# A change to a kernel

A Trainium2 kernel in raw Bass for eight cores. Each change is traced through the code before it is run; then its result is given, and at the end why.

## The inputs

From the reference program:

~~~python
kernel_name = 'mk_macaron_d2_jaxref_r8_dd94d2'
~~~

The reference program's inputs, by name, type and shape, before any split over the cores:

~~~text
L0_attn_x_bld: float32 [16, 512, 128]
L0_attn_Wq: float32 [128, 16, 64]
L0_attn_Wkv_down: float32 [128, 32]
L0_attn_Wk_up: float32 [32, 16, 64]
L0_attn_Wv_up: float32 [32, 16, 64]
L0_attn_Wout: float32 [16, 64, 128]
L0_ffn_gate_w: float32 [128, 8]
L0_ffn_gate_b: float32 [8]
L0_ffn_expert_w: float32 [8, 128, 128]
L0_ffn_expert_b: float32 [8, 128]
L1_attn_w_qkv: float32 [128, 3072]
L1_attn_w_out: float32 [1024, 128]
L1_attn_b_out: float32 [128]
L1_attn_w_th: float32 [16, 16]
L1_ffn_prototypes: float32 [32, 128]
L1_ffn_B: float32 [32, 16, 128]
L1_ffn_A: float32 [32, 128, 16]
L1_ffn_bias: float32 [32, 128]
L1_ffn_temp: float32 []
~~~

## The kernel

This version passes the check below. Parts that the changes do not touch are left out, as marked.

~~~python
import concourse.bass as bass
from concourse import mybir
from contextlib import ExitStack
F32 = mybir.dt.float32
BF16 = mybir.dt.bfloat16
F32R = mybir.dt.float32r
ALU = mybir.AluOpType
ACT = mybir.ActivationFunctionType
AX = mybir.AxisListType
P = 128
CORES = 8
NB, L, D = 16 // CORES, 512, 128
NT = L // P
H, HD = 16, 64
HG = 4
NG = H // HG
NC = H // 2
NE = 8
LD = 32
NPROTO, RANK = 32, 16
# ... lines 21 to 34 left out
        self.sem, self.per = nc.alloc_semaphore(name), per
    def at(self, use, k=None):
        return use * self.per + (self.per if k is None else k)
class Chain(Signal):
    def begin(self, use):
        self.count = use * self.per
    def step(self):
        self.count += 1
        return self.count
class Side:
# ... lines 45 to 47 left out
    def start(self, plan, slots):
        assert not self.plan
        self.plan, self.length, self.slots, self.slot = list(plan), len(plan), slots, 0
# ... lines 51 to 54 left out
    def tick(self, n=1):
        self.slot += n
        self.run_to(max(0, self.length - self.length * self.slot // self.slots))
    def finish(self):
        self.run_to(0)
# ... lines 60 to 119 left out
        self.norm = Norm(nc, sb, m, "moe")
# ... lines 121 to 128 left out
        self.xnT = sb("moe_xnT", [P, L])
# ... lines 130 to 134 left out
        self.parts, self.pairs, self.summed, self.done = s("parts", NT), s("pairs_summed", NT), s("parts_summed", NT), s("x_added", NT)
# ... lines 136 to 140 left out
        nc, m, norm = self.nc, self.m, self.norm
# ... lines 142 to 233 left out
        def tick(use, b, t):
            if t == 1:
                self.norm.pool_rstd(pool, use)
            elif t in (13, 15, 17, 19):
                k = (t - 13) // 2
                q = k % 2
                pool.wait_ge(self.parts.sem, self.parts.at(use, k + 1))
                nc.gpsimd.tensor_tensor(self.sum2[:, q], self.part[:, q, 0:2], self.part[:, q, 2:4], ALU.add).then_inc(self.pairs.sem, 1)
                pool.wait_ge(self.pairs.sem, self.pairs.at(use, k + 1))
                if k >= 2:
                    pool.wait_ge(self.done.sem, self.done.at(use, k - 1))
                nc.gpsimd.tensor_tensor(self.total[:, q], self.sum2[:, q, 0], self.sum2[:, q, 1], ALU.add).then_inc(self.summed.sem, 1)
        return tick
    def tensor(self, pe):
        nc, m, norm = self.nc, self.m, self.norm
# ... lines 249 to 280 left out
class Proto:
# ... lines 282 to 285 left out
        self.norm = Norm(nc, sb, m, "proto")
# ... lines 287 to 296 left out
        self.xnT = sb("proto_xnT", [P, L])
# ... lines 298 to 302 left out
        self.o, self.done = s("up"), s("x_added")
# ... lines 304 to 309 left out
    def vector(self, dve):
        nc, m, norm = self.nc, self.m, self.norm
        d2, eq, key, first, second, small, top, near = self.d2, self.eq, self.key, self.first, self.second, self.small, self.top, self.near
        def smallest(value, onehot, at, done):
# ... lines 314 to 321 left out
            dve.wait_ge(top.sem, top.step())
            nc.vector.tensor_tensor(onehot, key[:, :, :], bc(kmax, 2, NPROTO), ALU.is_equal).then_inc(done.sem, 1)
# ... lines 324 to 329 left out
        def tick(use, b, t):
            if t == 0:
                if use:
                    dve.wait_ge(self.done.sem, self.done.at(use - 1))
# ... lines 334 to 337 left out
            elif t == 6:
                near.begin(use)
                dve.wait_ge(self.cross.sem, self.cross.at(use))
                nc.vector.scalar_tensor_tensor(d2[:, :, :], m.side[1][:, 0:P].rearrange("p (k n) -> p k n", n=NPROTO),
                                               -2.0, bc(m.proto_sq[:, :], 1, NT), ALU.mult, ALU.add).then_inc(near.sem, 1)
                dve.wait_ge(near.sem, near.step())
                dve.wait_ge(self.sq.sem, self.sq.at(use))
                nc.vector.tensor_tensor(d2[:, :, :], d2[:, :, :], bc(self.x2[:, :], 2, NPROTO), ALU.add).then_inc(near.sem, 1)
                dve.wait_ge(near.sem, near.step())
                nc.vector.tensor_scalar(d2[:, :, :], d2[:, :, :], 0.0, None, ALU.max).then_inc(near.sem, 1)
                dve.wait_ge(near.sem, near.step())
            elif t == 7:
                top.begin(use)
                smallest(d2[:, :, :], first[:, :, :], 0, top)
                dve.wait_ge(top.sem, top.step())
                nc.vector.scalar_tensor_tensor(self.rest[:, :, :], first[:, :, :], BIG, d2[:, :, :], ALU.mult, ALU.add).then_inc(top.sem, 1)
                dve.wait_ge(top.sem, top.step())
            elif t == 8:
                smallest(self.rest[:, :, :], second[:, :, :], 2, self.pair_done)
            elif t == 10:
                dve.wait_ge(self.dist_done.sem, self.dist_done.at(use))
                nc.vector.tensor_tensor(small[:, 4, :], self.dist[:, 1, :], self.dist[:, 0, :], ALU.subtract).then_inc(self.gap.sem, 1)
            elif t == 12:
                dve.wait_ge(self.pair_done.sem, self.pair_done.at(use))
                dve.wait_ge(self.e_done.sem, self.e_done.at(use))
                nc.vector.tensor_scalar(small[:, 6, :], small[:, 5, :], 1.0, None, ALU.add).then_inc(top.sem, 1)
                dve.wait_ge(top.sem, top.step())
                nc.vector.reciprocal(small[:, 7, :], small[:, 6, :]).then_inc(top.sem, 1)
                dve.wait_ge(top.sem, top.step())
# ... lines 367 to 369 left out
                dve.wait_ge(top.sem, top.step())
# ... lines 371 to 373 left out
                dve.wait_ge(top.sem, top.step())
                nc.vector.tensor_tensor(self.w[:, :, :], first[:, :, :], second[:, :, :], ALU.add).then_inc(self.w_done.sem, 1)
# ... lines 376 to 378 left out
            elif t == 24:
                dve.wait_ge(self.o.sem, self.o.at(use))
                xb = m.x[:, b * NT:(b + 1) * NT, :]
                nc.vector.tensor_tensor(xb, xb, m.side[0].rearrange("p (k o) -> p k o", o=D), ALU.add).then_inc(self.done.sem, 1)
        return tick
    def scalar(self, act):
        nc, m = self.nc, self.m
        def tick(use, b, t):
# ... lines 387 to 394 left out
            elif t == 11:
                act.wait_ge(self.gap.sem, self.gap.at(use))
                nc.scalar.activation(self.small[:, 5, :], self.small[:, 4, :], ACT.Exp, scale=m.neg_inv_t[:, 0:1]).then_inc(self.e_done.sem, 1)
            elif t == 14:
                act.wait_ge(self.wt_ps.sem, self.wt_ps.at(use))
                nc.scalar.copy(self.wT[:, :], m.side[1][:, 0:P]).then_inc(self.wt_sb.sem, 1)
# ... lines 401 to 408 left out
        def tick(use, b, t):
            if t == 1:
                self.norm.pool_rstd(pool, use)
            elif t == 9:
                pool.wait_ge(self.pair_done.sem, self.pair_done.at(use))
                nc.gpsimd.tensor_tensor(self.dist[:, :, :], self.small[:, 0:3:2, :], m.half[:, :, :], ALU.pow).then_inc(self.dist_done.sem, 1)
        return tick
    def tensor(self, pe):
        nc, m, norm = self.nc, self.m, self.norm
# ... lines 418 to 472 left out
class Fold:
# ... lines 474 to 478 left out
        self.products, self.copied = s("products", 5), s("products_copied", 5)
# ... lines 480 to 484 left out
    def vector(self, dve):
        nc, m = self.nc, self.m
        def tick(use, b, t):
            if t == 0:
                nc.vector.tensor_reduce(m.row_mask[:, :], m.ident[:, :].rearrange("p (g l) -> p l g", l=DL),
                                        AX.X, ALU.add).then_inc(self.mask_done.sem, 1)
                nc.vector.tensor_tensor(m.proto2[:, :], m.protoT[:, :], m.protoT[:, :], ALU.mult).then_inc(self.sq_done.sem, 1)
                dve.wait_ge(self.mask_done.sem, 1)
                nc.vector.tensor_tensor(m.kron[:, :, :], bc(m.th_rows[:, :], 2, DL), bc(m.row_mask[:, :], 1, H),
                                        ALU.mult).then_inc(self.kron_done.sem, 1)
            elif t == 1:
                x, y = m.temp[:, 0:1], m.temp[:, 1:2]
                self.temp.begin(0)
                nc.vector.tensor_scalar(y, x, -1.0, None, ALU.mult).then_inc(self.temp.sem, 1)
                dve.wait_ge(self.temp.sem, self.temp.step())
                nc.vector.tensor_tensor(y, x, y, ALU.max).then_inc(self.temp.sem, 1)
                dve.wait_ge(self.temp.sem, self.temp.step())
                nc.vector.tensor_scalar(y, y, 0.1, -1.0, ALU.max, ALU.mult).then_inc(self.temp.sem, 1)
                dve.wait_ge(self.temp.sem, self.temp.step())
                nc.vector.reciprocal(m.neg_inv_t[:, :], y)
        return tick
    def tensor(self, pe):
        nc, m = self.nc, self.m
        def mix(n):
            if n:
                pe.wait_ge(self.copied.sem, n)
            nc.tensor.matmul(m.side[(n + 1) % 2], m.kron[:, :, :].rearrange("p h l -> p (h l)"),
                             m.rows[:, n * L:(n + 1) * L], start=True, stop=True).then_inc(self.products.sem, 1)
        def tick(use, b, t):
            if t == 1:
                pe.wait_ge(*m.side_free_for_fold)
                pe.wait_ge(self.sq_done.sem, 1)
                nc.tensor.matmul(m.side[0][:, 0:NPROTO], m.ones[:, :], m.proto2[:, :], start=True, stop=True).then_inc(self.products.sem, 1)
                pe.wait_ge(self.kron_done.sem, 1)
                pe.wait_ge(self.rows_in.sem, 16)
                mix(0)
            elif t == 3:
                mix(1)
                mix(2)
            elif t == 5:
                mix(3)
        return tick
    def scalar(self, act):
        nc, m = self.nc, self.m
        def copy_mixed(n):
            act.wait_ge(self.products.sem, n + 2)
            nc.scalar.copy(m.fold_buf[:, n * L:(n + 1) * L], m.side[(n + 1) % 2]).then_inc(self.copied.sem, 1)
        def tick(use, b, t):
            if t == 2:
                act.wait_ge(self.products.sem, 1)
                nc.scalar.copy(m.proto_sq[:, :], m.side[0][:, 0:NPROTO]).then_inc(self.copied.sem, 1)
                act.wait_ge(self.rows_in.sem, 16)
                copy_mixed(0)
            elif t == 4:
                copy_mixed(1)
                copy_mixed(2)
            elif t == 6:
                copy_mixed(3)
# ... lines 543 to 545 left out
    def sync(self, sp):
# ... lines 547 to 549 left out
        sp.dma_start(m.rows[:, :], self.per_g.rearrange("g (l e) o -> (g l) (e o)", l=DL)).then_inc(self.rows_in.sem, 16)
        sp.wait_ge(self.rows_in.sem, 16)
        sp.wait_ge(self.copied.sem, 5)
        sp.dma_start(self.per_h.rearrange("h (l e) o -> (h l) (e o)", l=DL), m.fold_buf[:, :]).then_inc(self.m1_out.sem, 16)
        sp.wait_ge(self.m1_out.sem, 16)
        sp.dma_start(m.M1[:, :, :], self.per_h.rearrange("h d o -> d h o")).then_inc(self.m1_in.sem, 16)
        sp.wait_ge(self.m1_in.sem, 16)
class Latent:
# ... lines 558 to 586 stand in the diff
        self.nmax = sb("latent_nmax", [P, 2, HG])
# ... lines 588 to 594 stand in the diff
        before = sum(1 + (v % NT >= 2) for v in range(u))
        n = (self.unit(u)[1] + 1) * P
# ... lines 597 to 608 stand in the diff
    def by_dve(self, job):
# ... lines 610 to 616 stand in the diff
        return sum(self.by_dve(j) == dve for j in self.turn_jobs[:n])
    def freed(self, job):
        kind, b, n = job
# ... lines 620 to 648 stand in the diff
                dve.wait_ge(self.exp.sem, self.exp.at(u))
                nc.vector.reciprocal(self.rinv[:, u % 4, :], self.rsum[:, u % 4, :]).then_inc(self.inv.sem, 1)
        def copy_back(jobs):
            for job in jobs:
                if self.by_dve(job):
                    _, u, k = job
                    dve.wait_ge(self.turned.sem, self.turn_jobs.index(job) + 1)
                    nc.vector.tensor_copy(self.pT[:, u % 2, k, :], self.bank(job)).then_inc(self.back[True].sem, 1)
        def add(outs):
            for job in outs:
                _, b, qb = job
                dve.wait_ge(self.o.sem, self.o.at(b, qb + 1))
                xq = m.x[:, b * NT + qb, :]
                nc.vector.tensor_tensor(xq, xq, self.bank(job)[:, 0:D], ALU.add).then_inc(self.added.sem, 1)
        dve.wait_ge(m.moe.done.sem, m.moe.done.at(0))
        norm.vector_stats(dve, 0, 0)
# ... lines 665 to 712 stand in the diff
                if not self.by_dve(job):
                    _, u, k = job
# ... lines 715 to 747 stand in the diff
    def pool(self, pool, side):
        nc = self.nc
        def normalise(u):
            if 0 <= u < self.UNITS:
                pool.wait_ge(self.inv.sem, self.inv.at(u))
                for start, end in self.halves(u)[1]:
                    pu = self.p[:, u % 4, :, start:end]
                    nc.gpsimd.tensor_tensor(pu, pu, bc(self.rinv[:, u % 4, :], 2, end - start), ALU.mult).then_inc(self.normed.sem, 1)
        self.norm.pool_rstd(pool, 0)
# ... lines 757 to 768 stand in the diff
        taken = iter(enumerate(self.jobs))
# ... lines 770 to 778 stand in the diff
            for job in jobs:
                _, b, n = job
                bank = take(job)
                pe.wait_ge(norm.out.sem, norm.out.at(b))
                if n == 1:
                    for k in range(NT):
# ... lines 785 to 805 stand in the diff
                bank = take(job)
                pe.wait_ge(self.normed.sem, self.halves(u)[0] + 1 + k // 2)
                for j in range(HG):
# ... lines 809 to 827 stand in the diff
                bank = take(job)
                pe.wait_ge(self.z_sb.sem, self.z_sb.at(u))
                for g in range(NG):
                    last = nc.tensor.matmul(bank[:, 0:D], self.zT[:, b, qb, g, :], m.Wvo0[:, g, :], start=(g == 0), stop=(g == NG - 1))
                last.then_inc(self.o.sem, 1)
# ... lines 833 to 857 stand in the diff
class Local:
    NBK, WB = L // P, P // QW
    NPJ = H + NG
    SLOTS1 = 12 * (NBK - 1)
    SLOTS0 = NPJ // 2 + NG + SLOTS1
    def __init__(self, nc, m):
        self.nc, self.m = nc, m
        s = lambda name, per=1: Signal(nc, "local_" + name, per)
        self.scores, self.mx, self.exp, self.inv = s("scores", H), s("row_maxima", H), s("probabilities", H), s("row_sums_inverted", H)
        self.normed, self.turned = s("probabilities_normed", H), s("probabilities_transposed", H)
        self.back_act, self.back_dve = s("pT_copied_act", H // 2), s("pT_copied_dve", H // 2)
        self.proj, self.proj_act, self.proj_dve = s("projections", self.NPJ), s("projections_copied_act", self.NPJ // 2), s("projections_copied_dve", self.NPJ // 2)
        self.keys = s("windows_copied")
# ... lines 871 to 873 left out
    def allocate(self, sb):
        self.norm = Norm(self.nc, sb, self.m, "local")
        self.xnT = sb("local_xnT", [P, 2, QW + L])
        self.kwin = sb("kwin", [P, 2, NW, KW])
        self.xwin = sb("xwin", [KW, 2, NW, D])
        self.qT = sb("local_qT", [P, H, L])
        self.p = sb("local_p", [P, 2, H, KW])
        self.pT = sb("local_pT", [KW, 2, H, P])
        self.zT = sb("local_zT", [P, H, L])
        self.ot = sb("local_ot", [P, L])
        self.nmax = sb("local_nmax", [P, 2, H])
        self.rsum = sb("local_rsum", [P, 2, H])
        self.rinv = sb("local_rinv", [P, 2, H])
        self.psS, self.psP, self.psZ = self.m.main[0:2], self.m.main[2:4], self.m.main[4:6]
    def xnT_of(self, b):
        return self.xnT[:, b % 2, QW - 1:QW - 1 + L]
    def copy_projection(self, copy, b, n):
        if n < H:
            return copy(self.qT[:, n, :], self.psZ[n % 2][:, :])
        w = (n - H) * self.WB
        return copy(self.xwin[:, b % 2, w:w + self.WB, :], self.psZ[n % 2][0:KW, :].rearrange("k (w d) -> k w d", d=D))
    def pool(self, pool, side):
        nc = self.nc
        def normalise(b, bk, ticks):
            for g in range(NG):
# ... lines 899 to 901 left out
                pool.wait_ge(self.inv.sem, self.inv.at(b, bk * NG + g + 1))
# ... lines 903 to 917 left out
    def vector(self, dve, side):
        nc, m, norm = self.nc, self.m, self.norm
        def windows(b):
            dve.wait_ge(norm.out.sem, norm.out.at(b))
            xnT, kwin = self.xnT[:, b % 2], self.kwin[:, b % 2]
            nc.vector.tensor_copy(kwin[:, :, 0:QW], xnT[:, 0:L].rearrange("p (w k) -> p w k", k=QW))
            nc.vector.tensor_copy(kwin[:, :, QW:2 * QW], xnT[:, QW:QW + L].rearrange("p (w k) -> p w k", k=QW))
            nc.vector.tensor_copy(kwin[:, :, 2 * QW:KW], bc(xnT[:, QW - 1:QW], 1, NW)).then_inc(self.keys.sem, 1)
        def projection(b, n):
            dve.wait_ge(self.proj.sem, self.proj.at(b, n + 1))
            self.copy_projection(nc.vector.tensor_copy, b, n).then_inc(self.proj_dve.sem, 1)
            side.tick()
        def maximum(b, u):
            bk, g = divmod(u, NG)
            dve.wait_ge(self.scores.sem, self.scores.at(b, u + 1))
            nc.vector.tensor_reduce(self.nmax[:, bk % 2, g * HG:(g + 1) * HG],
                                    self.psS[u % 2][:, 0:HG * KW].rearrange("p (h k) -> p h k", k=KW),
                                    AX.X, ALU.max, negate=True).then_inc(self.mx.sem, 1)
        def invert(b, u):
            bk, g = divmod(u, NG)
            dve.wait_ge(self.exp.sem, self.exp.at(b, u + 1))
            hs = slice(g * HG, (g + 1) * HG)
            nc.vector.reciprocal(self.rinv[:, bk % 2, hs], self.rsum[:, bk % 2, hs]).then_inc(self.inv.sem, 1)
        def copy_z(b, n):
            dve.wait_ge(self.z.sem, self.z.at(b, n + 1))
            nc.vector.tensor_copy(self.zT[:, :, n * QW:(n + 1) * QW], self.psZ[1][:, :].rearrange("p (h q) -> p h q", q=QW)).then_inc(self.z_dve.sem, 1)
        def copy_back(b, u):
            bk, g = divmod(u, NG)
            dve.wait_ge(self.turned.sem, self.turned.at(b, u + 1))
            nc.vector.tensor_copy(self.pT[:, bk % 2, g * HG:(g + 1) * HG, :],
                                  self.psP[1][0:KW, :].rearrange("k (h q) -> k h q", q=P)).then_inc(self.back_dve.sem, 1)
        nc.vector.memset(self.xnT[:, :, :], 0.0).then_inc(self.cleared.sem, 1)
        dve.wait_ge(m.proto.done.sem, m.proto.done.at(0))
# ... lines 951 to 963 left out
        for b in range(NB):
# ... lines 965 to 992 left out
            if more:
                side.finish()
                dve.wait_ge(m.proto.done.sem, m.proto.done.at(b + 1))
# ... lines 996 to 1019 left out
            nc.vector.tensor_tensor(xb, xb, self.psZ[1].rearrange("p (k o) -> p k o", o=D), ALU.add).then_inc(self.added.sem, 1)
# ... lines 1021 to 1023 left out
    def scalar(self, act, side):
        nc, m, norm = self.nc, self.m, self.norm
        def projection(b, n):
            act.wait_ge(self.proj.sem, self.proj.at(b, n + 1))
            self.copy_projection(nc.scalar.copy, b, n).then_inc(self.proj_act.sem, 1)
            side.tick()
        def exponents(b, u):
            bk, g = divmod(u, NG)
            act.wait_ge(self.mx.sem, self.mx.at(b, u + 1))
# ... lines 1033 to 1036 left out
            last.then_inc(self.exp.sem, 1)
        def copy_z(b, n):
            act.wait_ge(self.z.sem, self.z.at(b, n + 1))
            nc.scalar.copy(self.zT[:, :, n * QW:(n + 1) * QW], self.psZ[0][:, :].rearrange("p (h q) -> p h q", q=QW)).then_inc(self.z_act.sem, 1)
        def copy_back(b, u):
            bk, g = divmod(u, NG)
            act.wait_ge(self.turned.sem, self.turned.at(b, u + 1))
            nc.scalar.copy(self.pT[:, bk % 2, g * HG:(g + 1) * HG, :],
                           self.psP[0][0:KW, :].rearrange("k (h q) -> k h q", q=P)).then_inc(self.back_act.sem, 1)
# ... lines 1046 to 1054 left out
        for b in range(NB):
# ... lines 1056 to 1091 left out
            nc.scalar.activation(self.ot[:, 1:L], self.psZ[1][:, 0:L - 1], ACT.Identity, bias=m.b_out[:, 0:1]).then_inc(self.o_sb.sem, 1)
# ... lines 1093 to 1097 left out
    def tensor(self, pe, side):
        nc, m, norm = self.nc, self.m, self.norm
        def project(b, n):
            if n >= 2:
                copied = (self.proj_act, self.proj_dve)[n % 2]
                pe.wait_ge(copied.sem, copied.at(b, n // 2))
            if n < H:
                last = nc.tensor.matmul(self.psZ[n % 2][:, :], m.Wqk1[:, n, :], self.xnT[:, b % 2, QW:QW + L], start=True, stop=True)
            else:
                if n == H:
                    pe.wait_ge(self.keys.sem, self.keys.at(b))
                for j in range(self.WB):
                    last = nc.tensor.transpose(self.psZ[n % 2][0:KW, j * D:(j + 1) * D],
                                               self.kwin[:, b % 2, (n - H) * self.WB + j, :], m.ident[:, :])
            last.then_inc(self.proj.sem, 1)
            if n % 2:
                side.tick()
        def score(b, u):
            bk, g = divmod(u, NG)
            if b or u >= 2:
                pe.wait_ge(self.exp.sem, self.exp.at(b, u - 1))
            out = self.psS[u % 2]
            nc.tensor.matmul(out[:, 0:HG * KW], m.identb[:, :],
                             m.window[:, min(bk, 1), :, :].rearrange("p h k -> p (h k)"),
                             start=True, stop=False, skip_group_check=True)
            for i in range(HG):
                for j in range(self.WB):
                    q = bk * P + j * QW
                    last = nc.tensor.matmul(out[j * QW:(j + 1) * QW, i * KW:(i + 1) * KW],
                                            self.qT[:, g * HG + i, q:q + QW], self.kwin[:, b % 2, bk * self.WB + j, :],
                                            start=False, stop=(i == HG - 1), skip_group_check=True)
            last.then_inc(self.scores.sem, 1)
        def turn(b, u):
            bk, g = divmod(u, NG)
            if u >= 2:
                back = (self.back_act, self.back_dve)[u % 2]
# ... lines 1134 to 1139 left out
        def attend(b, n):
            bk, j = divmod(n, self.WB)
            if j == 0:
                pe.wait_ge(self.back_act.sem, self.back_act.at(b, (bk + 1) * NG // 2))
                pe.wait_ge(self.back_dve.sem, self.back_dve.at(b, (bk + 1) * NG // 2))
            if n < 2:
                copied = (self.proj_act, self.proj_dve)[n]
                pe.wait_ge(copied.sem, copied.at(b))
                if n == 1 and b:
                    pe.wait_ge(self.added.sem, self.added.at(b - 1))
            elif n in (12, 13) and b + 1 < NB:
                copied = (self.proj_act, self.proj_dve)[n % 2]
                pe.wait_ge(copied.sem, copied.at(b + 1))
            else:
                copied = (self.z_act, self.z_dve)[n % 2]
                pe.wait_ge(copied.sem, copied.at(b, n // 2))
# ... lines 1156 to 1168 left out
        for b in range(NB):
# ... lines 1170 to 1220 left out
            nc.tensor.matmul(self.psZ[0][:, 0:2], m.M_first[:, :], self.xnT[:, b % 2, QW - 1:QW + 1], start=True, stop=True).then_inc(self.first.sem, 1)
# ... lines 1222 to 1235 left out
def prepare(nc, m, a, sb, side_of):
    sem = lambda name: nc.alloc_semaphore("prep_" + name)
    cleared, filled, ident_ready = sem("cleared"), sem("filled"), sem("ident_ready")
    causal_ready, rows_cleared, window_steps, masks_ready = sem("masks_causal"), sem("masks_cleared"), sem("window_steps"), sem("masks_ready")
    made, copied = sem("made"), sem("copied")
# ... lines 1241 to 1255 left out
    causal = sb("causal32", [P, P])
    window = sb("window32", [P, 2, HG, KW])
    back = sb("rank_int", [P, NPROTO], mybir.dt.int32)
# ... lines 1259 to 1293 left out
    banks, moe_ticks = m.main, len(m.first_side)
    halves = [(s, q) for s in range(2) for q in (0, 4)]
    with nc.Block() as block:
        @block.sync
        def _(sp):
            x_view = lambda b: a["x_in"][b].rearrange("(k p) d -> p k d", p=P)
            sp.dma_start(m.x[:, 0:NT, :], x_view(0)).then_inc(m.x_loaded[0], 16)
            for dst, src in first_loads:
                sp.dma_start(dst, src).then_inc(first_loaded, 16)
            for dst, src in latent_loads:
                sp.dma_start(dst, src).then_inc(latent_loaded, 16)
            for dst, src in proto_loads:
                sp.dma_start(dst, src).then_inc(proto_loaded, 16)
# ... lines 1307 to 1311 left out
            for dst, src in local_loads:
                sp.dma_start(dst, src).then_inc(local_loaded, 16)
# ... lines 1314 to 1319 left out
        def _(pool):
# ... lines 1321 to 1331 left out
            nc.gpsimd.memset(causal[:, :], 0.0).then_inc(rows_cleared, 1)
            nc.gpsimd.memset(window[:, :, :, :], 0.0).then_inc(rows_cleared, 1)
            nc.gpsimd.iota(back[:, :], pattern=[[-1, NPROTO]], base=NPROTO, channel_multiplier=0).then_inc(rows_cleared, 1)
# ... lines 1335 to 1351 left out
            nc.gpsimd.tensor_copy(m.causal[:, :], causal[:, :]).then_inc(masks_ready, 1)
            nc.gpsimd.tensor_copy(m.window[:, :, :, :], window[:, :, :, :]).then_inc(masks_ready, 1)
            nc.gpsimd.tensor_copy(m.identb[:, :], m.ident[:, :]).then_inc(masks_ready, 1)
            nc.gpsimd.tensor_copy(m.rank_back[:, :], back[:, :]).then_inc(masks_ready, 1)
            side.finish()
        @block.vector
        def _(dve):
# ... lines 1359 to 1362 left out
            side.finish()
        @block.scalar
        def _(act):
# ... lines 1366 to 1368 left out
            def next_bank():
                nonlocal count
                act.wait_ge(made, count + 1)
                count += 1
                return banks[(count - 1) % len(banks)]
            def copy_transposes(groups):
                for dst, srcs, _ in groups:
                    rows = sum(x.shape[0] for x in srcs)
                    src = next_bank()[:, 0:rows]
                    if len(dst.shape) == 3:
                        src = src.rearrange("p (c n) -> p c n", c=len(srcs))
# ... lines 1380 to 1391 stand in the diff
                for j in (s, s + 2):
                    rows = slice(j * LD, (j + 1) * LD)
                    last = nc.scalar.copy(m.Wvo0[rows, :, :], bank[rows, :].rearrange("p (g o) -> p g o", o=D))
                last.then_inc(copied, 1)
                side.tick()
            copy_transposes(transposes[first_local:])
            Wqk1 = m.Wqk1[:, :, :].rearrange("p (c s) n -> p c s n", s=2)
            for s, q in halves:
                nc.scalar.mul(Wqk1[:, q:q + 4, s, :], next_bank().rearrange("p (c n) -> p c n", c=4), HD ** -0.5).then_inc(copied, 1)
                side.tick()
            per_g = m.fold_buf[:, :].rearrange("p (c s o) -> p c s o", s=2, o=D)
            for s, q in halves:
                nc.scalar.copy(per_g[:, q:q + 4, s, :], next_bank().rearrange("p (c o) -> p c o", c=4)).then_inc(copied, 1)
                side.tick()
            nc.scalar.copy(m.M_first[:, :], next_bank()[:, 0:D]).then_inc(copied, 1)
            side.finish()
        @block.tensor
        def _(pe):
# ... lines 1410 to 1412 left out
            def next_bank():
                nonlocal count
                if count >= len(banks):
                    pe.wait_ge(copied, count - len(banks) + 1)
                count += 1
                return banks[(count - 1) % len(banks)]
            def transpose(groups):
                for _, srcs, loaded in groups:
                    pe.wait_ge(*loaded)
                    bank, rows = next_bank(), srcs[0].shape[0]
# ... lines 1423 to 1428 left out
            pe.wait_ge(copied, n_latent)
# ... lines 1430 to 1444 left out
            pe.wait_ge(copied, len(transposes) + 4)
# ... lines 1446 to 1457 left out
            bank = next_bank()
            for c in range(NC):
                last = nc.tensor.matmul(bank[:, 0:D], T1[:, 2, c, :], wo1[:, c, :], start=(c == 0), stop=(c == NC - 1))
            last.then_inc(made, 1)
            side.finish()
def program(nc, x_in, Wq0, Wkv_down, Wk_up, Wv_up, Wout0, gate_w, gate_b, expert_w, expert_b,
# ... lines 1464 to 1466 left out
    ctx = ExitStack()
    with ctx:
        class m:
            pass
        def allocator(stack):
            return lambda name, shape, dt=F32: stack.enter_context(nc.sbuf_tensor(name, shape, dt))
        sb = allocator(ctx)
        m.x = sb("x_res", [P, NB * NT, D])
# ... lines 1475 to 1482 left out
        m.rank_back = sb("rank_back", [P, NPROTO])
        m.protoT = sb("protoT", [P, NPROTO])
        m.proto_sq = sb("proto_sq", [P, NPROTO])
        m.proto_b = sb("proto_b", [P, NT, D])
        m.temp = sb("temp", [P, 2])
# ... lines 1488 to 1494 stand in the diff
        m.M1 = sb("M1", [P, H, D])
        m.M_first = sb("M_first", [P, D])
        m.b_out = sb("b_out", [P, 1])
# ... lines 1498 to 1504 stand in the diff
        fold, latent, local = Fold(nc, sb, m), Latent(nc, m), Local(nc, m)
        m.x_for_moe = [(m.x_loaded[0], 16), (m.x_loaded[1], 16), (latent.added.sem, latent.added.at(0)), (latent.added.sem, latent.added.at(1))]
        m.x_for_proto = [(moe.done.sem, moe.done.at(2)), (moe.done.sem, moe.done.at(3)),
                         (local.added.sem, local.added.at(0)), (local.added.sem, local.added.at(1))]
        m.side_free_for_fold = (moe.done.sem, moe.done.at(1))
        m.side_free_for_moe = {2: (fold.copied.sem, 5)}
# ... lines 1511 to 1523 stand in the diff
        m.side_steps = side_steps
        def side_of(engine, eng):
            programs = {"vector": lambda x: x.vector(eng), "scalar": lambda x: x.scalar(eng),
                        "pool": lambda x: x.pool(eng), "tensor": lambda x: x.tensor(eng)}[engine]
            return Side({"moe": programs(moe), "proto": programs(proto), "fold": programs(fold)})
        with ExitStack() as fold_stack:
            fsb = allocator(fold_stack)
            m.ones = fsb("ones", [P, P])
            m.fold_buf = fsb("fold_buf", [P, H * D])
            m.rows = fsb("rows", [P, H * D])
            m.th_rows = fsb("th_rows", [P, H])
            m.row_mask = fsb("row_mask", [P, DL])
            m.kron = fsb("kron", [P, H, DL])
            m.proto2 = fsb("proto2", [P, NPROTO])
            with ExitStack() as stack:
                prepare(nc, m, inputs, allocator(stack), side_of)
            nc.all_engine_barrier()
            with ExitStack() as stack:
                latent.allocate(allocator(stack))
                with nc.Block() as block:
                    @block.sync
                    def _(sp):
                        fold.sync(sp)
                    @block.gpsimd
                    def _(pool):
                        side = side_of("pool", pool)
                        side.start(beside_latent0, latent.PROLOGUE + 4 * FIRST_STEPS)
                        latent.pool(pool, side)
                    @block.vector
                    def _(dve):
# ... lines 1554 to 1557 left out
                    def _(act):
# ... lines 1559 to 1562 left out
                    def _(pe):
# ... lines 1564 to 1567 left out
        with ExitStack() as stack:
            local.allocate(allocator(stack))
            with nc.Block() as block:
                @block.sync
                def _(sp):
                    for b in range(NB):
                        sp.wait_ge(proto.done.sem, proto.done.at(2 + b))
                        sp.dma_start(out[b].rearrange("(k p) d -> p k d", p=P), m.x[:, b * NT:(b + 1) * NT, :]).then_inc(stored, 16)
                    sp.wait_ge(stored, 16 * NB)
                @block.gpsimd
                def _(pool):
# ... lines 1579 to 1582 left out
                def _(dve):
# ... lines 1584 to 1587 left out
                def _(act):
# ... lines 1589 to 1592 left out
                def _(pe):
# ... lines 1594 to 1620 left out
~~~

## The check

Each version is built for the chip and then run in the instruction-level simulator with its race detector on. The run must end, and the outputs must be finite and agree with the reference within bounds. A version can fail by a data race, a semaphore race, a deadlock, NaN or inf, wrong values, a read of memory that it has not written, or a refusal by the build. The simulator fills memory that was never written with NaN and refuses most reads of bytes that still belong to an earlier tile.

## Change 1, to the kernel above

~~~diff
--- before.py
+++ after.py
@@ -558,29 +558,29 @@
     NU = NT * NG
     UNITS = NB * NU
     STEPS = UNITS + 5
-    NPJ = H + 2
-    NORM_STEP = 9
-    PROLOGUE = 5 + 2 + HG
+    NPJ = NG + 2
+    NORM_STEP = 10
+    PROLOGUE = 5 + 3
+    PAIRS = HG // 2
     def __init__(self, nc, m):
         self.nc, self.m = nc, m
         s = lambda name, per=1: Signal(nc, "latent_" + name, per)
-        self.proj, self.high, self.low = s("projections", self.NPJ), s("high_parts", self.NPJ - 1), s("projections_done", self.NPJ)
-        self.scores, self.mx, self.exp = s("scores", HG), s("row_maxima", HG), s("probabilities", HG)
+        self.proj, self.keys, self.values, self.queries = s("projections", self.NPJ), s("keys_copied"), s("values_copied"), s("queries_copied", NG)
+        self.scores, self.mx, self.exp = s("scores", HG), s("row_maxima", self.PAIRS), s("probabilities", HG)
         self.inv, self.normed, self.turned = s("row_sums_inverted"), s("probabilities_normed"), s("probabilities_transposed")
         self.back = {True: s("pT_copied_dve"), False: s("pT_copied_act")}
         self.z, self.z_sb, self.o, self.added = s("z"), s("z_copied"), s("attended", NT), s("x_added", NT)
-        self.jobs = [("norm", 0, 0)] + [("proj", 0, n) for n in range(2 + HG)]
+        self.jobs = [("norm", 0, 0)] + [("proj", 0, n) for n in range(3)]
         for step in range(self.STEPS):
-            turns, projections = self.turns(step - 2), self.projections(step)
-            self.jobs += turns[:2] + projections[:1] + turns[2:] + projections[1:] + self.outs(step - 4)
-            if step == self.NORM_STEP + 2:
+            self.jobs += self.attends(step - 3) + self.turns(step - 2) + self.projections(step) + self.outs(step - 4)
+            if step == self.NORM_STEP + 1:
                 self.jobs.append(("norm", 1, 0))
         self.turn_jobs = [j for j in self.jobs if j[0] == "turn"]
     def allocate(self, sb):
         self.norm = Norm(self.nc, sb, self.m, "latent")
         self.xnT = sb("latent_xnT", [P, NB, L])
-        self.qS = sb("q_stack", [P, 2 * HG, L], F32R)
-        self.latS = sb("latent_stack", [P, NB, L], F32R)
+        self.q = sb("latent_q", [P, NB, NG, L])
+        self.kT = sb("latent_kT", [P, NB, L])
         self.lat = sb("lat", [P, NB, NT, LD])
         self.p = sb("latent_p", [P, 4, HG, L])
         self.pT = sb("latent_pT", [P, 2, NT, L])
@@ -588,7 +588,7 @@
         self.rsum = sb("latent_rsum", [P, 4, HG])
         self.rinv = sb("latent_rinv", [P, 4, HG])
         self.zT = sb("latent_zT", [P, NB, NT, NG, P])
-        self.psS, self.psJ, self.psZ = self.m.main[0:2], self.m.main[2:5], self.m.main[5][:, 0:P]
+        self.psS, self.psJ = self.m.psum[:, 0:HG, :], self.m.main[HG:HG + 2]
     def unit(self, u):
         return u // self.NU, u % NT, u % self.NU // NT
     def halves(self, u):
@@ -597,12 +597,14 @@
         return before, [(0, n)] if n <= 2 * P else [(0, 2 * P), (2 * P, n)]
     def turns(self, u):
         return [("turn", u, k) for k in range(self.unit(u)[1] + 1)] if 0 <= u < self.UNITS else []
+    def attends(self, u):
+        return [("attend", u, 0)] if 0 <= u < self.UNITS else []
     def projections(self, step):
         group, i = step // NT + 1, step % NT
         if step >= self.UNITS - NT:
             return []
         b, g = divmod(group, NG)
-        jobs = ([[0], [1, 2], [3], [4, 5]] if g == 0 else [[2 + g * HG + j] for j in range(HG)])[i]
+        jobs = ([[0], [1], [2], []] if g == 0 else [[2 + g], [], [], []])[i]
         return [("proj", b, n) for n in jobs]
     def outs(self, u):
         return [("out", self.unit(u)[0], self.unit(u)[1])] if 0 <= u < self.UNITS and self.unit(u)[2] == NG - 1 else []
@@ -610,7 +612,7 @@
         qb, k = self.unit(job[1])[1], job[2]
         return (qb == 3 and k in (1, 3)) or (qb == 2 and k == 1)
     def bank(self, job):
-        return self.psJ[self.jobs.index(job) % 3]
+        return self.psJ[self.jobs.index(job) % 2]
     def turned_through(self, u):
         return sum(j[1] <= u for j in self.turn_jobs)
     def copies(self, dve, n):
@@ -620,29 +622,27 @@
         if kind == "turn":
             dve = self.by_dve(job)
             return self.back[dve].sem, self.copies(dve, self.turn_jobs.index(job) + 1)
+        if kind == "attend":
+            return self.z_sb.sem, self.z_sb.at(b)
         if kind == "proj":
-            return self.low.sem, self.low.at(b, n + 1)
+            return ((self.keys.sem, self.keys.at(b)) if n == 0 else (self.values.sem, self.values.at(b)) if n == 1
+                    else (self.queries.sem, self.queries.at(b, n - 1)))
         if kind == "out":
             return self.added.sem, self.added.at(b, n + 1)
         return self.norm.out.sem, self.norm.out.at(b)
     def vector(self, dve, side):
         nc, m, norm = self.nc, self.m, self.norm
-        def lower(b, n):
-            bank = self.bank(("proj", b, n))
-            if n == 1:
-                dve.wait_ge(self.proj.sem, self.proj.at(b, n + 1))
-                nc.vector.tensor_copy(self.lat[:, b, :, :], bank[:, 0:NT * LD].rearrange("p (k c) -> p k c", c=LD)).then_inc(self.low.sem, 1)
-                return
-            dve.wait_ge(self.high.sem, self.high.at(b, max(n, 1)))
-            stack, rows = (self.qS[:, (n - 2) % (2 * HG), :], [(2 * LD, 4 * LD)]) if n else (self.latS[:, b, :], [(LD, 2 * LD), (3 * LD, P)])
-            for r0, r1 in rows:
-                last = nc.vector.tensor_tensor(stack[r0:r1], bank[r0:r1, :], stack[r0:r1].bitcast(F32), ALU.subtract)
-            last.then_inc(self.low.sem, 1)
-        def maximum(u, j):
+        def copy_values(jobs):
+            for job in jobs:
+                _, b, n = job
+                if n == 1:
+                    dve.wait_ge(self.proj.sem, self.proj.at(b, n + 1))
+                    nc.vector.tensor_copy(self.lat[:, b, :, :], self.bank(job)[:, 0:NT * LD].rearrange("p (k c) -> p k c", c=LD)).then_inc(self.values.sem, 1)
+        def maximum(u, i):
             if u >= self.UNITS:
                 return
-            dve.wait_ge(self.scores.sem, self.scores.at(u, j + 1))
-            nc.vector.tensor_reduce(self.nmax[:, u % 2, j:j + 1], self.psS[(u * HG + j) % 2][:, 0:(self.unit(u)[1] + 1) * P],
+            dve.wait_ge(self.scores.sem, self.scores.at(u, 2 * i + 2))
+            nc.vector.tensor_reduce(self.nmax[:, u % 2, 2 * i:2 * i + 2], self.psS[:, 2 * i:2 * i + 2, 0:(self.unit(u)[1] + 1) * P],
                                     AX.X, ALU.max, negate=True).then_inc(self.mx.sem, 1)
         def invert(u):
             if 0 <= u < self.UNITS:
@@ -665,48 +665,45 @@
         side.tick(2)
         norm.vector_apply(dve, 0, 0)
         side.tick(3)
-        for n in range(2 + HG):
-            lower(0, n)
+        for n in range(3):
+            copy_values([("proj", 0, n)])
             side.tick()
         for s in range(self.STEPS):
             m.side_steps(side, s)
+            add(self.outs(s - 5))
+            copy_back(self.turns(s - 2)[:2])
             maximum(s, 0)
-            add(self.outs(s - 5))
-            invert(s - 1)
             side.tick()
             maximum(s, 1)
-            copy_back(self.turns(s - 2)[:2])
-            side.tick()
-            maximum(s, 2)
-            side.tick()
-            maximum(s, 3)
-            for _, b, n in self.projections(s)[:1]:
-                lower(b, n)
+            side.tick()
             copy_back(self.turns(s - 2)[2:])
-            for _, b, n in self.projections(s)[1:]:
-                lower(b, n)
+            copy_values(self.projections(s))
+            side.tick()
             if s == self.NORM_STEP:
                 dve.wait_ge(m.moe.done.sem, m.moe.done.at(1))
                 norm.vector_stats(dve, 1, 1)
-            if s == self.NORM_STEP + 1:
                 norm.vector_apply(dve, 1, 1)
             side.tick()
+            invert(s)
         side.finish()
     def scalar(self, act, side):
         nc, norm = self.nc, self.norm
-        def raise_(b, n):
-            if n != 1:
-                act.wait_ge(self.proj.sem, self.proj.at(b, n + 1))
-                nc.scalar.copy(self.qS[:, (n - 2) % (2 * HG), :] if n else self.latS[:, b, :],
-                               self.bank(("proj", b, n))).then_inc(self.high.sem, 1)
+        def copy_projection(jobs):
+            for job in jobs:
+                _, b, n = job
+                if n != 1:
+                    act.wait_ge(self.proj.sem, self.proj.at(b, n + 1))
+                    dst, done = (self.q[:, b, n - 2, :], self.queries) if n else (self.kT[:, b, :], self.keys)
+                    nc.scalar.copy(dst, self.bank(job)).then_inc(done.sem, 1)
         def exponent(u, j):
             if u >= self.UNITS:
                 return
             n = (self.unit(u)[1] + 1) * P
             if u >= 4 and j == 0:
                 act.wait_ge(self.turned.sem, self.turned_through(u - 4))
-            act.wait_ge(self.mx.sem, self.mx.at(u, j + 1))
-            nc.scalar.activation(self.p[:, u % 4, j, 0:n], self.psS[(u * HG + j) % 2][:, 0:n], ACT.Exp,
+            if j % 2 == 0:
+                act.wait_ge(self.mx.sem, self.mx.at(u, j // 2 + 1))
+            nc.scalar.activation(self.p[:, u % 4, j, 0:n], self.psS[:, j, 0:n], ACT.Exp,
                                  bias=self.nmax[:, u % 2, j:j + 1], accum_out=self.rsum[:, u % 4, j:j + 1]).then_inc(self.exp.sem, 1)
         def copy_back(jobs):
             for job in jobs:
@@ -715,33 +712,30 @@
                     act.wait_ge(self.turned.sem, self.turn_jobs.index(job) + 1)
                     nc.scalar.copy(self.pT[:, u % 2, k, :], self.bank(job)).then_inc(self.back[False].sem, 1)
         def copy_z(u):
-            if 0 <= u < self.UNITS:
+            for job in self.attends(u):
                 b, qb, g = self.unit(u)
                 act.wait_ge(self.z.sem, self.z.at(u))
-                nc.scalar.copy(self.zT[:, b, qb, g, :], self.psZ).then_inc(self.z_sb.sem, 1)
+                nc.scalar.copy(self.zT[:, b, qb, g, :], self.bank(job)[:, 0:P]).then_inc(self.z_sb.sem, 1)
         side.tick(2)
         norm.scalar(act, 0, self.bank(("norm", 0, 0)), self.xnT[:, 0, :])
         side.tick(3)
-        for n in range(2 + HG):
-            raise_(0, n)
+        for n in range(3):
+            copy_projection([("proj", 0, n)])
             side.tick()
         for s in range(self.STEPS):
             self.m.side_steps(side, s)
+            copy_z(s - 3)
+            copy_back(self.turns(s - 2)[:2])
             exponent(s, 0)
-            copy_back(self.turns(s - 2)[:2])
             side.tick()
             exponent(s, 1)
-            copy_z(s - 3)
             side.tick()
             exponent(s, 2)
-            for _, b, n in self.projections(s)[:1]:
-                raise_(b, n)
+            copy_back(self.turns(s - 2)[2:])
             side.tick()
             exponent(s, 3)
-            copy_back(self.turns(s - 2)[2:])
-            for _, b, n in self.projections(s)[1:]:
-                raise_(b, n)
-            if s == self.NORM_STEP + 2:
+            copy_projection(self.projections(s))
+            if s == self.NORM_STEP + 1:
                 norm.scalar(act, 1, self.bank(("norm", 1, 0)), self.xnT[:, 1, :])
             side.tick()
         side.finish()
@@ -757,12 +751,11 @@
         side.tick(self.PROLOGUE)
         for s in range(self.STEPS):
             self.m.side_steps(side, s)
-            side.tick()
             normalise(s - 1)
             side.tick(2)
-            if s == self.NORM_STEP + 1:
+            if s == self.NORM_STEP:
                 self.norm.pool_rstd(pool, 1)
-            side.tick()
+            side.tick(2)
         side.finish()
     def tensor(self, pe, side):
         nc, m, norm = self.nc, self.m, self.norm
@@ -770,9 +763,9 @@
         def take(job):
             n, planned = next(taken)
             assert planned == job, (planned, job)
-            if n >= 3:
-                pe.wait_ge(*self.freed(self.jobs[n - 3]))
-            return self.psJ[n % 3]
+            if n >= 2:
+                pe.wait_ge(*self.freed(self.jobs[n - 2]))
+            return self.psJ[n % 2]
         def turn_norm(b):
             norm.tensor(pe, b, take(("norm", b, 0)))
         def project(jobs):
@@ -785,21 +778,23 @@
                         last = nc.tensor.matmul(bank[:, k * LD:(k + 1) * LD], self.xnT[:, b, k * P:(k + 1) * P],
                                                 m.Wdown[:, 0:LD], start=True, stop=True)
                 else:
-                    last = nc.tensor.matmul(bank, m.Wqk0[:, n - 2, :] if n else m.Wdown[:, :], self.xnT[:, b, :], start=True, stop=True)
+                    last = nc.tensor.matmul(bank, m.Wqk0[:, (n - 2) * P:(n - 1) * P] if n else m.Wdown[:, :], self.xnT[:, b, :], start=True, stop=True)
                 last.then_inc(self.proj.sem, 1)
-        def score(u, j):
+        def score(u):
             if u >= self.UNITS:
                 return
             b, qb, g = self.unit(u)
-            n, i = (qb + 1) * P, u * HG + j
-            bank = self.psS[i % 2]
+            n = (qb + 1) * P
             if qb == 0:
-                pe.wait_ge(self.low.sem, self.low.at(b, 2 + g * HG + j + 1))
-            if i >= 2:
-                pe.wait_ge(self.exp.sem, i - 1)
-            nc.tensor.matmul(bank[:, 0:n], self.qS[:, i // (NT * HG) % 2 * HG + j, qb * P:(qb + 1) * P], self.latS[:, b, 0:n],
-                             start=True, stop=False)
-            nc.tensor.matmul(bank[:, qb * P:n], m.identb[:, :], m.causal[:, :], start=False, stop=True).then_inc(self.scores.sem, 1)
+                pe.wait_ge(self.keys.sem, self.keys.at(b))
+                pe.wait_ge(self.queries.sem, self.queries.at(b, g + 1))
+            if u:
+                pe.wait_ge(self.exp.sem, self.exp.at(u - 1))
+            for j in range(HG):
+                c = slice(j * LD, (j + 1) * LD)
+                nc.tensor.matmul(self.psS[:, j, 0:n], self.q[c, b, g, qb * P:(qb + 1) * P], self.kT[c, b, 0:n], start=True, stop=False)
+            for j in range(HG):
+                nc.tensor.matmul(self.psS[:, j, qb * P:n], m.identb[:, :], m.causal[:, :], start=False, stop=True).then_inc(self.scores.sem, 1)
         def turn(jobs):
             for job in jobs:
                 _, u, k = job
@@ -809,19 +804,19 @@
                     last = nc.tensor.transpose(bank[:, j * P:(j + 1) * P], self.p[:, u % 4, j, k * P:(k + 1) * P], m.ident[:, :])
                 last.then_inc(self.turned.sem, 1)
         def attend(u):
-            if not 0 <= u < self.UNITS:
-                return
-            b, qb, _ = self.unit(u)
-            for dve in (True, False):
-                if self.copies(dve, self.turned_through(u)):
-                    pe.wait_ge(self.back[dve].sem, self.copies(dve, self.turned_through(u)))
-            if u:
-                pe.wait_ge(self.z_sb.sem, self.z_sb.at(u - 1))
-            for k in range(qb + 1):
-                for j in range(HG):
-                    last = nc.tensor.matmul(self.psZ[j * LD:(j + 1) * LD, :], self.lat[:, b, k, :],
-                                            self.pT[:, u % 2, k, j * P:(j + 1) * P], start=(k == 0), stop=(k == qb))
-            last.then_inc(self.z.sem, 1)
+            for job in self.attends(u):
+                b, qb, _ = self.unit(u)
+                bank = take(job)
+                for dve in (True, False):
+                    if self.copies(dve, self.turned_through(u)):
+                        pe.wait_ge(self.back[dve].sem, self.copies(dve, self.turned_through(u)))
+                if u < NT:
+                    pe.wait_ge(self.values.sem, self.values.at(b))
+                for k in range(qb + 1):
+                    for j in range(HG):
+                        last = nc.tensor.matmul(bank[j * LD:(j + 1) * LD, 0:P], self.lat[:, b, k, :],
+                                                self.pT[:, u % 2, k, j * P:(j + 1) * P], start=(k == 0), stop=(k == qb))
+                last.then_inc(self.z.sem, 1)
         def project_out(u):
             for job in self.outs(u):
                 _, b, qb = job
@@ -833,25 +828,20 @@
         side.tick(2)
         turn_norm(0)
         side.tick(3)
-        for job in self.jobs[1:3 + HG]:
+        for job in self.jobs[1:4]:
             project([job])
             side.tick()
         for s in range(self.STEPS):
             m.side_steps(side, s)
-            score(s, 0)
+            attend(s - 3)
             turn(self.turns(s - 2)[:2])
-            side.tick()
-            score(s, 1)
-            attend(s - 3)
-            side.tick()
-            score(s, 2)
-            project(self.projections(s)[:1])
-            side.tick()
-            score(s, 3)
+            score(s)
+            side.tick(2)
             turn(self.turns(s - 2)[2:])
-            project(self.projections(s)[1:])
+            side.tick()
+            project(self.projections(s))
             project_out(s - 4)
-            if s == self.NORM_STEP + 2:
+            if s == self.NORM_STEP + 1:
                 turn_norm(1)
             side.tick()
         side.finish()
@@ -1380,12 +1370,9 @@
                     nc.scalar.copy(dst, src).then_inc(copied, 1)
                     side.tick()
             copy_transposes(transposes[:first_local])
-            Wqk0 = m.Wqk0[:, :, :].rearrange("p (c s) (r n) -> p c s r n", s=2, n=LD)
+            Wqk0 = m.Wqk0[:, :].rearrange("p (c s n) -> p c s n", s=2, n=LD)
             for s in range(2):
-                bank = next_bank()
-                for r in range(HG):
-                    last = nc.scalar.mul(Wqk0[:, :, s, r, :], bank[:, 0:NC * LD].rearrange("p (c n) -> p c n", c=NC), HD ** -0.5)
-                last.then_inc(copied, 1)
+                nc.scalar.mul(Wqk0[:, :, s, :], next_bank()[:, 0:NC * LD].rearrange("p (c n) -> p c n", c=NC), HD ** -0.5).then_inc(copied, 1)
                 side.tick()
             for s in range(2):
                 bank = next_bank()
@@ -1488,7 +1475,7 @@
         m.neg_inv_t = sb("neg_inv_t", [P, 1])
         m.BT = sb("BT", [P, NR // P, P])
         m.AT = sb("AT", [P, NR // P, D])
-        m.Wqk0 = sb("Wqk0", [P, H, HG * LD])
+        m.Wqk0 = sb("Wqk0", [P, H * LD])
         m.Wvo0 = sb("Wvo0", [P, H // HG, D])
         m.Wdown = sb("Wdown", [P, HG * LD])
         m.Wqk1 = sb("Wqk1", [P, H, D])
@@ -1498,7 +1485,8 @@
         m.identb = sb("identb", [P, P], BF16)
         m.causal = sb("causal", [P, P], BF16)
         m.window = sb("window", [P, 2, HG, KW], BF16)
-        banks = [ctx.enter_context(nc.psum_tensor(f"bank{i}", [P, L], F32))[:, :] for i in range(8)]
+        m.psum = ctx.enter_context(nc.psum_tensor("bank", [P, 8, L], F32))
+        banks = [m.psum[:, i, :] for i in range(8)]
         m.main, m.side = banks[0:6], banks[6:8]
         m.x_loaded = [nc.alloc_semaphore(f"x{b}_loaded") for b in range(NB)]
         m.moe, m.proto = moe, proto = Moe(nc, sb, m), Proto(nc, sb, m)
@@ -1511,13 +1499,17 @@
         def ticks(name, stage, use, b):
             return [(name, use, b, t) for t in range(stage.TICKS)]
         m.first_side = ticks("moe", moe, 0, 0)
-        beside_latent0 = ticks("moe", moe, 1, 1) + ticks("fold", fold, 0, 0)
+        beside_latent0 = ticks("moe", moe, 1, 1)
+        beside_latent01 = ticks("fold", fold, 0, 0)
         beside_latent1 = ticks("moe", moe, 2, 0) + ticks("proto", proto, 0, 0)
         beside_local0 = ticks("moe", moe, 3, 1) + ticks("proto", proto, 1, 1)
         m.after_local = [ticks("proto", proto, 2 + b, b) for b in range(NB)]
         SWITCH = latent.NU + 5
         FIRST_STEPS = latent.NORM_STEP
         def side_steps(side, s):
+            if s == FIRST_STEPS:
+                side.finish()
+                side.start(beside_latent01, 4 * (SWITCH - FIRST_STEPS))
             if s == SWITCH:
                 side.finish()
                 side.start(beside_latent1, 4 * (latent.STEPS - SWITCH))
~~~

### Trace

1. Diff in order.
 - Constants: `NPJ` 6, `NORM_STEP` 10, `PROLOGUE` 8, `PAIRS` 2. Semaphores `high`/`low` become `keys`, `values`, `queries`; `mx` counts 2 per unit. Job order per step: attend(s-3), turns(s-2), projections(s), outs(s-4), norm at step 11.
 - `allocate`: `qS`/`latS` become fp32 `q`, `kT`. `psS` is banks 0-3, `psJ` banks 4-5; `psZ` is gone.
 - `attends`, `projections`, `bank`, `freed`: two-bank rotation.
 - vector, scalar, pool and tensor: reordered. Maxima span two banks; scores are four K=32 matmuls plus masks.
 - prepare: `Wqk0` becomes [P, 512].
 - program: one PSUM tensor of 8 banks; fold runs beside steps 10-20.

2. Space and shapes. `q` is 2·4·512·4 = 16384 bytes, like `qS`; `kT` is 4096, like `latS`; `Wqk0` falls from 8192 to 2048. PSUM is 8·2048 = 16384 bytes, exactly the eight banks of before. No growth.

3. Does `Wqk0` keep the head order? The view `(c s n)` gives head 2c+s at column 32·head. `m.Wqk0[:, (n - 2) * P:(n - 1) * P]` takes heads 4g..4g+3, so head j of the group lands on partitions 32j..32j+31. `kT` needs the latent on each band of 32. The old code took high rows in bands 0 and 2 and low rows in bands 1 and 3 out of one product with `m.Wdown[:, :]`, so `Wdown` holds four copies. The `copied` count stays one per s.

4. Legality of the new score matmuls. `self.q[c, b, g, ...]` and `self.kT[c, b, 0:n]` start at the same partition 0/32/64/96, K=32, M=128, N≤512, both fp32. The Trainium skill's TensorE page allows row tiles at those starts. Two different row tiles of one mode must not write one bank together (PSUM page); here tile j always writes bank j. Mask j then adds with the full array, a different mode, into bank j. `start=True` sets the bits of columns 0:n on all quadrants, so `start=False` adds. Each bank has only one group open.

5. Score semaphores. Unit 0: masks bring `scores` to 1,2,3,4; maximum(0,0) waits 2, maximum(0,1) waits 4. Each reads only its own pair of banks, so masks 2 and 3 may run beside the first. The reduce input is [P,2,n], output [P,2]. Its one PSUM tensor input crosses two banks, which the errata page says trn2 can do. `mx` becomes 1, 2; exponent j=0 waits 1, j=2 waits 2; j=1 and j=3 inherit from queue order. Unit 17: score waits `exp.at(16)` = 68, and those exponents followed the maxima, so no reader is left. `nmax[u % 2]` is safe through the same wait.

6. Does `take` match the planned order? PE: attend, turn[:2], score (no job), turn[2:], project, project_out, norm at 11. This is the list order. Prologue: norm, proj 0, 1, 2, and `self.jobs[1:4]`. All tuples are unique, so `index` is sound.

7. Rotation, heavy step 17: A(14), T0..T3 of unit 15, O(13). A waits for the projection of step 16 (ACT end of 16). T0 waits for O(12): DVE begins step 17 with `add(self.outs(s - 5))`, ahead of its copy_back. T1 waits `z_sb` of 14: ACT copies z first. T2 waits for T0's copy (ACT before exponent 0), T3 for T1's (DVE before maximum 0). O waits for T2, copied by ACT after exponent(17,2), which needs only scores already issued. No cycle.

8. Light steps. Step 0: proj(0,3) is job 4 and waits job 2, `values` 1. Step 2: T0 waits proj 2. Step 3: A(0) waits proj 3. Step 14: A(11), T0 of unit 12, proj(1,2), which waits A's `z_sb`. Step 11: A(8), T0, T1 of unit 9, norm, which waits T0's ACT copy. Step 12: A(9) waits T1, T0 waits `norm.out`, given by ACT at the end of step 11. Last: O(31) at step 35, added at step 36. All feed forward.

9. Suspicion: `if u < NT` makes attend wait `values` for b=0 only; unit 16 reads `lat[:, 1]`. Proj(1,1) is issued at step 13. The second job after it, T0 of unit 12 in step 14, must call `freed` on it and so waits `values.at(1)` = 2. Attend(16) comes at step 19 on the same queue, behind that wait.

10. Batch 1 inputs. DVE at step 10 waits `moe.done.at(1)`; `side_steps` at s=10 finishes the moe plan first on every engine. Pool does rstd at step 10 after normalise(9), which needs invert(9) of DVE step 9. Transposes come at 11, projections at 12, 13, 14. Score(16) waits keys 2 and queries 5; ACT made query 5 in step 14.

11. Reuse of `p`, `rinv`, `pT`. exponent(u≥4) waits for `turned_through(u - 4)`, which follows `normed`. invert(u) waits exp(u), and so comes behind normalise(u-4). `pT[u % 2]` is rewritten after turn(u) at step u+2; attend(u-2) was on PE at step u+1, and matmuls end in program order. Moving `invert` to the end of step s gives Pool `inv.at(s)` before its step s+1.

12. Side slots. Prologue 2+3+3 = 8; each engine ticks 4 per step (Pool 2+2). Moe gets 8+40 slots, fold 4·11 = 44. Could a main wait before a side slot need another engine's work after it? By steps 7-8 every PE wait before slot 1 of s is served by work before slot 1 of s. T2/T3 are served by step tops; the bank wait before slot 4 is served before slot 3. `fold` waits `moe.done.at(1)`, already reached. moe use 2 starts at step 21 with `latent.added.at(0)` = 4 from DVE step 20. Fold ends before 21, meeting `side_free_for_moe` 5. The bodies of Side and Norm and the fold pool program are left out.

13. Numerics: the products are now plain fp32 over K=32 in place of split F32R; the mask sum and bias are unchanged. Nothing looser enters.

14. Weighing: no fault found. The riskiest new access is attend on `lat[:, 1]` without its own wait, closed by `pe.wait_ge(*self.freed(self.jobs[n - 2]))`. What remains open is how the build treats fp32 row tiles at partition 96 and a two-bank reduce; the stated rules allow both. The forecast is a pass.

Verdict before the run: it passes the check (chance of passing: 86 in 100).

### Result

The version passed the check. It also gave the right result on a Trainium2 chip.

## Why change 1 passed

A near version deadlocked:

~~~text
DeadlockException: Deadlock detected!
simulate(): machine quiescent with 5 timeline(s) still parked — deadlock:
  Core 0: DVE waits for PE, PE waits for DVE.
  Core 0: DVE is stuck at I-1015 (EventSemaphore, just before kernel.py:656): latent_probabilities_transposed (Sem173) is 36 and must be >= 38. PE I-2505 (Matmult, kernel.py:804) would add 1, but comes 5 instructions after I-2500, where PE is stuck; 43 more instructions would add to it.
[cut]
~~~

From that version to this one:

~~~diff
--- before.py
+++ after.py
@@ -671,9 +671,9 @@
         for s in range(self.STEPS):
             m.side_steps(side, s)
+            add(self.outs(s - 5))
             copy_back(self.turns(s - 2)[:2])
             maximum(s, 0)
             side.tick()
             maximum(s, 1)
-            add(self.outs(s - 5))
             side.tick()
             copy_back(self.turns(s - 2)[2:])
~~~

The tightest place is the two-bank rotation at step 17. The jobs there run attend(14), the four turns of unit 15, then the out of unit 13. Step 16 ended with proj(1,3) and the out of unit 12. `take` waits for `self.freed(self.jobs[n - 2])`, so turn 0 of unit 15 needs the bank of the out of unit 12, which only DVE's `add` frees. Passing code puts `add(self.outs(s - 5))` ahead of `copy_back(self.turns(s - 2)[:2])`, so DVE frees the bank before it waits for turns.

The near version calls `add` after `maximum(s, 1)`. Units 0 to 14 make 30 + 1 + 2 + 3 = 36 turns. DVE's first copy of unit 15 is k=1, turn number 38. That matches the message: `latent_probabilities_transposed` is 36 and must be >= 38, while PE is stuck 5 instructions before the matmult that adds the next turn. The message does not name PE's semaphore, but it says that PE waits for DVE, which rules out Pool's `normed`; by the job list, the bank wait of turn 0 is on `added`, whose increment sits behind DVE's own wait. The code's program order, with the in-order queues, decides the case.

The trace in hindsight. The forecast was right. Step 7 decided it: it worked step 17 and stated that turn 0 of unit 15 waits for the out of unit 12 and that DVE begins with `add(self.outs(s - 5))`, exactly the line the near version moved. Recounted, its job pairs, step 8's, the 68 of step 5 and the 44 slots of step 12 hold. The four copies in `Wdown` (step 3) were inferred from the old products, since the load is not printed; step 12 rested partly on left-out bodies of Side, Norm and the fold pool program. The pass, with the right result on the chip, settles both doubts left open in step 14: fp32 row tiles up to partition 96 and the reduce over two banks.

To carry over. When a bank rotation shrinks and several job kinds share it, list for the fullest step which job frees each bank, and check that the freeing engine does that work before its own wait on a job that comes later in the same list.
